# A change to a kernel

A Trainium2 kernel in raw Bass. Each change is traced through the code before it is run; then its result is given, and at the end why.

## The inputs

The reference program's inputs, by name, type and shape:

~~~text
x: float32 [8, 64, 512]
ctx_1024: float32 [8, 1601, 512]
mask_SxS2_ik0: int32 [64, 1601]
L0_xattn_Wq: float32 [512, 512]
L0_xattn_Wk: float32 [512, 512]
L0_xattn_Wv: float32 [512, 512]
L0_xattn_gru_wih: float32 [1536, 512]
L0_xattn_gru_whh: float32 [1536, 512]
L0_xattn_gru_bih: float32 [1536]
L0_xattn_gru_bhh: float32 [1536]
L0_xattn_slot_norm_w: float32 [512]
L0_xattn_input_norm_w: float32 [512]
L0_attn_ln_w: float32 [512]
L0_attn_ln_b: float32 [512]
L0_attn_A_log: float32 [512, 16]
L0_attn_B_mat: float32 [512, 16]
L0_attn_C_mat: float32 [512, 16]
L0_attn_D_vec: float32 [512]
L0_attn_out_w: float32 [512, 512]
L0_attn_out_b: float32 [512]
L0_attn_ln2_w: float32 [512]
L0_attn_ln2_b: float32 [512]
L0_attn_ffn1_w: float32 [2048, 512]
L0_attn_ffn1_b: float32 [2048]
L0_attn_ffn2_w: float32 [512, 2048]
L0_attn_ffn2_b: float32 [512]
L0_ffn_conv_w: float32 [512, 512, 3]
L0_ffn_conv_b: float32 [512]
L0_ffn_wqkv: float32 [1536, 512]
L0_ffn_bqkv: float32 [1536]
L0_ffn_wo: float32 [512, 512]
L0_ffn_bo: float32 [512]
L0_ffn_ln1_g: float32 [512]
L0_ffn_ln1_b: float32 [512]
L0_ffn_gate_w: float32 [512, 8]
L0_ffn_gate_b: float32 [8]
L0_ffn_w1: float32 [8, 512, 2048]
L0_ffn_b1: float32 [8, 2048]
L0_ffn_w2: float32 [8, 2048, 512]
L0_ffn_b2: float32 [8, 512]
L0_ffn_ln2_g: float32 [512]
L0_ffn_ln2_b: float32 [512]
L1_xattn_Wq: float32 [512, 512]
L1_xattn_bq: float32 [512]
L1_xattn_Wk: float32 [512, 512]
L1_xattn_bk: float32 [512]
L1_xattn_Wv: float32 [512, 512]
L1_xattn_bv: float32 [512]
L1_xattn_Wo: float32 [512, 512]
L1_xattn_bo: float32 [512]
L1_attn_Wq: float32 [512, 512]
L1_attn_bq: float32 [512]
L1_attn_Wk: float32 [512, 512]
L1_attn_bk: float32 [512]
L1_attn_Wv: float32 [512, 512]
L1_attn_bv: float32 [512]
L1_attn_Wo: float32 [512, 512]
L1_attn_bo: float32 [512]
L1_ffn_router_w: float32 [512, 8]
L1_ffn_w1: float32 [8, 512, 2048]
L1_ffn_w2: float32 [8, 2048, 512]
~~~

## The kernel

This version passes the check below. Parts that the changes do not touch are left out, as marked.

~~~python
import numpy as np
import concourse.bass as bass
from concourse import mybir
from contextlib import ExitStack, contextmanager
FP32, BF16, I32 = mybir.dt.float32, mybir.dt.bfloat16, mybir.dt.int32
FP32R = mybir.dt.float32r
ALU, ACT, AX = mybir.AluOpType, mybir.ActivationFunctionType, mybir.AxisListType
B, S, D = 8, 64, 512
T = B * S
P = 128
KC = D // P
M = 1601
# ... lines 13 to 16 left out
H, HD = 16, 32
G = H // KC
# ... lines 19 to 23 left out
MB = MP // 4
NEG = -1e30
AHEAD = 100
# ... lines 27 to 47 left out
SQ = ["ident", "ones_d", "ones", "blockmask", "causal", "earlier", "rot"]
class Marks:
    def __init__(self):
        self.at, self.per = {}, {}
# ... lines 52 to 60 left out
    def step(self, name=None, by=1):
        return self.load(self.own_key, name, by)
    def same(self, name, other=None):
        self.new.at[name] = self.new.at[other] if other else (self.own_key, self.count[self.own_key], self.inside)
    def done(self, name, back=0):
        key, n, loop = self.marks.at.get(name, (self.own_key, 1, None))
        per, reps = self.marks.per.get((loop, key), (0, 1))
        if loop is None:
            return self.sems[key], n
        if loop == self.inside:
            assert n - per * back >= 0, (name, n, per)
            return self.sems[key], n - per * back + self.i * per
        return self.sems[key], n + per * (reps - 1)
# ... lines 74 to 81 left out
        self.new.at[name] = (key, self.count[key], loop)
    def own(self):
        n = self.count.get(self.own_key, 0)
        if self.inside is not None:
            n = n + self.i * self.marks.per.get((self.inside, self.own_key), (0, 1))[0]
        return self.sems[self.own_key], n
    @contextmanager
    def loop(self, eng, name, reps):
        before = dict(self.count)
# ... lines 91 to 104 left out
def build(nc, marks, new, t, stages=(1, 2, 3, 4, 5, 6)):
    ctx = ExitStack()
    with ctx:
        address = {}
        def sb(name, shape, dt=FP32):
            address[name] = nc.sbuf_base
            return ctx.enter_context(nc.sbuf_tensor(name, shape, dt))
        def part(name, of, k=0, n=D):
            return nc.alloc_sbuf_tensor_at(name, [P, KC, n], FP32R, offset=address[of] + round(4 * k * KC * D))
        X = sb("X", [P, KC, T])
        TS = [sb(f"T{k}", [P, KC, T]) for k in range(6)]
# ... lines 116 to 126 left out
        C = {n: sq[:, k, :] for k, n in enumerate(SQ)}
# ... lines 128 to 134 left out
        rstd = sb("rstd", [P, T])
# ... lines 136 to 151 left out
        SLH, SLL = part("state_high", "RA", 2), part("state_low", "T1")
        SNH, SNL = part("update_high", "T5"), part("update_low", "PTs")
        SQ1 = nc.alloc_sbuf_tensor_at("squares1", [P, KC, T], FP32, offset=address["PTs"])
# ... lines 155 to 158 left out
        PS = ctx.enter_context(nc.psum_tensor("PS", [P, 8, 512], FP32))
        def v(name, c=0):
            k = VAT[name] + c
            return vec[:, k:k + 1]
# ... lines 163 to 166 left out
        def bank(k, n=512):
            return PS[:, k, 0:n]
# ... lines 169 to 185 left out
        slot, before, place = {}, {}, 0
# ... lines 187 to 204 left out
        def wt(name):
            return ring[slot[name]]
# ... lines 207 to 216 left out
        bank_reader = {}
        def linear_pe(pe, at, tag, terms, banks, outs, after=(), chunks=None):
            for due in at.last(*after):
                pe.wait_ge(*due)
            for n, oc in enumerate(outs):
# ... lines 222 to 224 left out
                for a, (w, x) in enumerate(terms):
                    if n == 0:
                        pe.wait_ge(*at.done(w))
                    for c in range(KC):
                        if chunks and n == 0 and a == 0:
                            pe.wait_ge(*at.done(f"{chunks}.{c}"))
                        mm = pe.matmul(bank(k), wt(w)[:, c, oc * P:(oc + 1) * P], x[:, c, :],
# ... lines 232 to 236 left out
        def linear_out(act, at, tag, banks, outs, op):
            for n, oc in enumerate(outs):
                act.wait_ge(*at.done(f"{tag}.{oc}"))
# ... lines 240 to 245 stand in the diff
            for c in range(KC):
                pe.wait_ge(*at.done(f"{tag}.square.{c}"))
# ... lines 248 to 291 stand in the diff
                    dve.tensor_scalar(y[:, c, :], y[:, c, :], v(b, c), None, ALU.add).then_inc(*at.step(f"{tag}.done.{c}"))
            at.same(f"{tag}.done")
        def triple(pe, ps, high, w, c, oc, xh, xl, start, stop):
# ... lines 295 to 298 left out
        SL, SN, UP, RG, ZG = TS[0], TS[1], TS[2], TS[3], TS[4]
        ss = PR[:, 0, :]
        A_ = PTs[:, :, :]
        UN = PR[:, 1, 2 * D:3 * D]
        asum = [kconv[:, :, :].rearrange("p c s -> p (c s)")[:, h * P:(h + 1) * P] for h in (0, 1)]
        stat = [misc[:, 16 * k:16 * k + 16] for k in range(4)]
        ssq = misc[:, 128:160].rearrange("p (u m) -> p u m", u=2)[:, :, 0:MT]
        rden = misc[:, 160:161]
        PAIRS = B // 2
        GATES = (0, 2, 1)
        GRU = [("whh0", "r", 0, True, False), ("wih0", "r", 0, False, True), ("whh2", "gh", 0, True, True),
               ("wih2", "gx", 4, True, True), ("whh1", "z", 0, True, False), ("wih1", "z", 0, False, True)]
        QP = PR[:, 1, D:2 * D].rearrange("p (c k) -> p c k", c=KC)
        CT1 = [[r[:, 0:KC * n0 * P].rearrange("p (c m) -> p c m", c=KC), r[:, KC * n0 * P:KC * MP].rearrange("p (c m) -> p c m", c=KC)]
               for r in (RA, RB)]
        CN0 = RC[:, 0:MT * D].rearrange("p (m d) -> p m d", d=D)
        CN1 = [TS[k // 4][:, k % 4, :] for k in range(12, 24)] + [PR[:, 1, 0:D]]
# ... lines 316 to 319 left out
        SPARE = [[pair(SN, 0), pair(SN, 1), pair(UP, 2), pair(UP, 3)],
                 [pair(SN, 0), pair(SN, 1), pair(SN, 2), pair(UP, 3)],
                 [pair(SN, 0), pair(SN, 1), pair(SN, 2), pair(SN, 3)]]
# ... lines 323 to 377 left out
        def s1_pe(pe, at):
            def merged(g):
                for kc in range(KC):
                    k = (7, 4)[kc % 2]
                    if bank_reader.get(k):
# ... lines 383 to 386 left out
                    for c in range(KC):
                        mm = pe.matmul(bank(k), wt("s1.wv")[:, c, kc * P:(kc + 1) * P], wt(f"s1.wih{g}")[:, c, :], start=(c == 0), stop=(c == KC - 1))
                    mm.then_inc(*at.step(f"s1.m{g}.{kc}"))
                    bank_reader[k] = f"s1.m{g}.{kc}.out"
                at.same(f"s1.wih{g}.used")
                at.same("s1.wv.used")
            def product(oc):
                if oc == 0:
                    pe.wait_ge(*at.done("s1.wq"))
                    pe.wait_ge(*at.done("s1.wk"))
                for c in range(KC):
# ... lines 398 to 411 stand in the diff
            for it in range(3):
                L = f"s1.{it}"
                def scores(b, h):
# ... lines 415 to 420 left out
                    for j in (0, 1):
                        pe.wait_ge(*at.done(bank_reader[2 * h + j]))
                        for c in range(KC):
                            for u in (0, 1):
                                mm = pe.matmul(PS[u * S:(u + 1) * S, 2 * h + j, 0:w], QP[:, c, u * S:(u + 1) * S],
# ... lines 426 to 428 left out
                def transposes(b, h):
# ... lines 430 to 437 left out
                    mm.then_inc(*at.step(f"{L}.T{h}.{b}"))
# ... lines 439 to 464 left out
                if it:
                    pe.wait_ge(*at.done(f"{L}.G"))
                for oc in range(KC):
                    if bank_reader.get(oc):
                        pe.wait_ge(*at.done(bank_reader[oc]))
                    for c in range(KC):
                        if oc == 0:
                            pe.wait_ge(*at.done(f"s1.{it - 1}.sl.{c}" if it else f"s1.ln.done.{c}"))
                            if it == 0:
                                pe.wait_ge(*at.done(f"s1.G.{c}.out"))
# ... lines 475 to 495 left out
                for k, (w, tag, banks, first, last) in enumerate(GRU):
                    xh, xl, ready = (SLH, SLL, "state") if w[:3] == "whh" else (SNH, SNL, "update")
                    pe.wait_ge(*at.done(f"{L}.{w}.low"))
                    for oc in range(KC):
                        if first and bank_reader.get(banks + oc):
                            pe.wait_ge(*at.done(bank_reader[banks + oc]))
                        for c in range(KC):
                            if oc == 0 and tag == "r":
                                pe.wait_ge(*at.done(f"{L}.{ready}.low{c}"))
# ... lines 505 to 511 left out
                    if last:
                        at.same(f"{L}.{w}.used")
                    else:
                        mm.then_inc(*at.step(f"{L}.{w}.used"))
        def s1_act(act, at):
            def product_out(oc):
                act.wait_ge(*at.done(f"s1.G.{oc}"))
                act.activation(wt("s1.0.G")[:, oc, :], bank(oc), ACT.Copy, scale=v("slot_w", oc)).then_inc(*at.step(f"s1.G.{oc}.out"))
            def merged_out(j, g):
                for kc in range(KC):
                    act.wait_ge(*at.done(f"s1.m{g}.{kc}"))
                    if j:
                        act.wait_ge(*at.done(f"s1.m{GATES[j - 1]}.stored"))
                    act.activation(SPARE[j][kc], bank((7, 4)[kc % 2]).rearrange("p (c k) -> p c k", c=KC), ACT.Copy,
                                   scale=v("in_w", kc)).then_inc(*at.step(f"s1.m{g}.{kc}.out"))
# ... lines 527 to 529 left out
            def q_out(L, oc):
                act.wait_ge(*at.done(f"{L}.q.{oc}"))
                act.activation(SN[:, oc, :], bank(oc), ACT.Copy, scale=inws[:, oc:oc + 1]).then_inc(*at.step(f"{L}.q.{oc}.out"))
# ... lines 533 to 538 left out
            def root(b):
                act.wait_ge(*at.done(f"s1.0.msq.{b}"))
                act.activation(ssq, ssq, ACT.Sqrt).then_inc(*at.step(f"s1.0.root.{b}"))
            act.activation(unread[:, :], C["ident"][:, 0:1], ACT.Sqrt).then_inc(*at.step())
            for c in range(KC):
# ... lines 544 to 551 stand in the diff
            act.dma_start(scratch[0], wt("s1.0.G")[:, :, :]).then_inc(*at.load("G_stored", "s1.G.stored"))
            for it in range(3):
                L = f"s1.{it}"
                if it:
                    act.activation(unread[:, :], C["ident"][:, 0:1], ACT.Sqrt).then_inc(*at.step())
                for c in range(KC):
                    act.wait_ge(*at.done(f"s1.{it - 1}.sl.{c}" if it else f"s1.ln.done.{c}"))
                    act.activation(SQ1[:, c, :], SL[:, c, :], ACT.Square).then_inc(*at.step(f"{L}.rms.square.{c}"))
# ... lines 560 to 562 left out
                act.wait_ge(*at.done(f"{L}.rms.var"))
                if it:
                    act.wait_ge(*at.done(f"s1.{it - 1}.qb.{PAIRS - 1}"))
                act.activation(rstd[:, :], bank(6), ACT.Sqrt, bias=v("eps6")).then_inc(*at.step(f"{L}.rms.root"))
# ... lines 567 to 573 left out
                def scores_out(b, h):
# ... lines 575 to 577 left out
                    if b:
                        act.wait_ge(*at.done(f"{L}.T{h}.{b - 1}"))
                    act.activation(ss[:, m0 * P:(m0 + mt) * P].rearrange("p (a m) -> p a m", a=2),
                                   PS[:, 2 * h:2 * h + 2, 0:w], ACT.Copy).then_inc(*at.step(f"{L}.S{h}.{b}.out"))
# ... lines 582 to 586 left out
                def updates_out(b):
# ... lines 588 to 590 left out
                    act.activation(pair(UP, b), bank(7).rearrange("p (c k) -> p c k", c=KC), ACT.Copy).then_inc(*at.step(f"{L}.ut.{b}"))
# ... lines 592 to 618 left out
                for c in range(KC):
                    act.activation(SNH[:, c, :], UP[:, c, :], ACT.Copy).then_inc(*at.step(f"{L}.update.high{c}"))
                high(2)
                for c in range(KC):
                    act.wait_ge(*at.done(f"{L}.r.{c}"))
                    act.activation(RG[:, c, :], bank(c), ACT.Sigmoid, bias=bsum[:, c:c + 1]).then_inc(*at.step(f"{L}.r.{c}.out"))
# ... lines 625 to 629 left out
                for c in range(KC):
                    act.wait_ge(*at.done(f"{L}.pre.{c}"))
                    act.activation(UP[:, c, :], UP[:, c, :], ACT.Tanh, bias=v("bih", 8 + c)).then_inc(*at.step(f"{L}.n.{c}"))
                if it == 2 and 2 in stages:
                    diagonals_act(act, at, range(DIAGS))
                for c in range(KC):
                    act.wait_ge(*at.done(f"{L}.z.{c}"))
                    act.activation(ZG[:, c, :], bank(c), ACT.Sigmoid, bias=bsum[:, 4 + c:5 + c]).then_inc(*at.step(f"{L}.z.{c}.out"))
# ... lines 638 to 649 left out
        def diagonals_act(act, at, which):
            act.wait_ge(*at.done("s2.response"))
            for n in which:
# ... lines 653 to 655 left out
                for j in range(g * LAGS, (g + 1) * LAGS):
                    act.activation(diag(c, j), C["ident"], ACT.Copy, scale=kconv[:, c, j:j + 1]).then_inc(*at.step(f"s2.diag.{c}.{g}"))
        def response_dve(dve, at):
            dve.wait_ge(*at.done("s2.powers"))
            dve.tensor_reduce(kconv[:, :, :].rearrange("p c j -> p j c"), pw, AX.X, ALU.add).then_inc(*at.step())
            dve.wait_ge(*at.own())
            dve.tensor_tensor(kconv[:, :, 0:1], kconv[:, :, 0:1], vec[:, VAT["D"]:VAT["D"] + 4].unsqueeze(2), ALU.add).then_inc(*at.step("s2.response"))
            dve.wait_ge(*at.own())
        def s1_dve(dve, at):
            dve.tensor_tensor(bsum[:, :], vec[:, VAT["bih"]:VAT["bih"] + 12], vec[:, VAT["bhh"]:VAT["bhh"] + 12], ALU.add)\
# ... lines 666 to 672 stand in the diff
                for m in range(m0, m0 + mt):
                    dve.wait_ge(*at.own())
                    dve.scalar_tensor_tensor(out=unused[2], in0=cn(1, m), scalar=1.0, in1=cn(1, m), op0=ALU.mult, op1=ALU.mult,
                                             accum_out=ssq[:, 1, m:m + 1]).then_inc(*at.step())
            def inverse_rms(b):
                dve.wait_ge(*at.done(f"s1.0.ssq.{b}"))
                dve.wait_ge(*at.own())
                dve.tensor_scalar(ssq, ssq, 1.0 / D, 1e-6, ALU.mult, ALU.add).then_inc(*at.step(f"s1.0.msq.{b}"))
                dve.wait_ge(*at.done(f"s1.0.root.{b}"))
                dve.reciprocal(RN[:, 2 * b:2 * b + 2, :], ssq).then_inc(*at.step())
# ... lines 683 to 688 left out
            def spread(a, mt):
                return a[:, 0:2 * mt].unsqueeze(2).broadcast_to([P, 2 * mt, S])
            for it in range(3):
# ... lines 692 to 694 left out
                dve.wait_ge(*at.done(f"{L}.rms.root"))
                dve.reciprocal(rstd[:, :], rstd[:, :]).then_inc(*at.step())
# ... lines 697 to 704 left out
                def shifted(b, h):
                    m0, mt = HALF[h]
                    x, mx = A_[:, m0:m0 + mt, :], stat[h]
                    dve.wait_ge(*at.done(f"{L}.T{h}.{b}"))
                    dve.tensor_tensor(x.rearrange("p m (u k) -> p m u k", u=2),
                                      PS[:, 4:6, :].rearrange("p a n -> p (a n)")[:, 0:mt * P].rearrange("p (m u k) -> p m u k", u=2, k=S),
                                      scale_of(b, h), ALU.mult).then_inc(*at.step(f"{L}.st{h}.{b}"))
                    dve.wait_ge(*at.own())
                    dve.tensor_reduce(mx[:, 0:2 * mt], grouped(x), AX.X, ALU.max).then_inc(*at.step())
                    dve.wait_ge(*at.own())
                    dve.tensor_tensor(grouped(x), grouped(x), spread(mx, mt), ALU.subtract).then_inc(*at.step(f"{L}.sub{h}.{b}"))
                def weights(b, h):
# ... lines 717 to 719 left out
                    dve.tensor_reduce(sm[:, 0:2 * mt], grouped(x), AX.X, ALU.add).then_inc(*at.step())
                    dve.wait_ge(*at.own())
                    dve.reciprocal(sm[:, 0:2 * mt], sm[:, 0:2 * mt]).then_inc(*at.step())
# ... lines 723 to 874 left out
        def expert_dve(dve, at, tag, w, raw):
            for k, x in enumerate(EXPERT):
                if k + 1 < len(EXPERT):
                    dve.wait_ge(*at.done(w(k + 1) + ".high"))
                    dve.tensor_tensor(ring_part[slot[w(k + 1)]][:, :, :], wt(w(k + 1))[:, :, :], high_at(k + 1)[:, :, :].bitcast(FP32),
                                      ALU.subtract).then_inc(*at.step(w(k + 1) + ".low"))
                if x[0] == "a":
                    s = int(x[1])
                    for oc in range(KC):
                        dve.wait_ge(*at.done(f"{tag}.h{s}.{oc}.out"))
                        dve.tensor_tensor(HL[s % 2][:, oc, :], raw[:, oc, :], HH[s % 2][:, oc, :].bitcast(FP32),
                                          ALU.subtract).then_inc(*at.step(f"{tag}.h{s}.{oc}.low"))
        def split_act(act, at, tag, x, ready):
            for c in range(KC):
                act.wait_ge(*at.done(f"{ready}.{c}"))
                act.activation(XH[:, c, :], x[:, c, :], ACT.Copy).then_inc(*at.step(f"{tag}.high{c}"))
        def split_dve(dve, at, tag, x):
            for c in range(KC):
                dve.wait_ge(*at.done(f"{tag}.high{c}"))
                dve.tensor_tensor(XL[:, c, :], x[:, c, :], XH[:, c, :].bitcast(FP32), ALU.subtract).then_inc(*at.step(f"{tag}.split"))
        abc = misc[:, 256:448].rearrange("p (a c n) -> p a c n", a=3, c=KC)
        R2, N2, Y2 = TS[0], TS[1], TS[2]
# ... lines 897 to 899 left out
        def s2_pool(pool, at):
            pool.wait_ge(*at.done("s2.decay"))
            pool.tensor_tensor(pw[:, 0], abc[:, 1], abc[:, 2], ALU.mult).then_inc(*at.step())
            for j in range(1, S):
                pool.wait_ge(*at.own())
                pool.tensor_tensor(pw[:, j], pw[:, j - 1], abc[:, 0], ALU.mult).then_inc(*at.step("s2.powers"))
            first_low_pool(pool, at, FFN)
        def s2_pe(pe, at):
            norm_pe(pe, at, "s2.ln", X, chunk_steps("x1.") if 1 in stages else ["x"])
            norm_pe(pe, at, "s2.ln1", R2, chunk_steps("s2.ln.done."))
            pe.wait_ge(*at.done("s2.ln1.done"))
# ... lines 911 to 922 left out
            norm_pe(pe, at, "s2.ln2", R2, chunk_steps("s2.out.", ".out"))
            for due in at.last("s2.split", *(f"s2.out.{c}.out" for c in range(KC))):
                pe.wait_ge(*due)
            expert_pe(pe, at, "s2.ffn", FFN, False)
            bank_reader.update({k: f"s2.ffn.h3.{k}.out" for k in range(4)})
            bank_reader.update({4 + k: f"s2.ffn.y{k}.out" for k in range(4)})
# ... lines 929 to 936 stand in the diff
                n = pe_from[c] * S
                act.activation(Y2[:, c, n:T], bank(c)[:, n:T], ACT.Silu).then_inc(*at.step())
# ... lines 939 to 945 stand in the diff
            if 1 not in stages:
                response_dve(dve, at)
            norm_dve(dve, at, "s2.ln", X, R2, xc=N2)
            dve.wait_ge(*at.own())
            norm_dve(dve, at, "s2.ln1", R2, N2, w="ln_w", b="ln_b", xc=N2)
            for c, b0, b1 in dve_shares:
                dve.tensor_scalar(Y2[:, c, b0 * S:b1 * S], N2[:, c, b0 * S:b1 * S], kconv[:, c, 0:1], None, ALU.mult).then_inc(*at.step("s2.conv"))
            for j in range(1, S):
                for c, b0, b1 in dve_shares:
                    dve.wait_ge(sems["vector_done"], at.count["vector_done"] - len(dve_shares) + 1)
                    dve.scalar_tensor_tensor(out=y[:, c, b0:b1, j:S], in0=xn[:, c, b0:b1, 0:S - j], scalar=kconv[:, c, j:j + 1],
                                                 in1=y[:, c, b0:b1, j:S], op0=ALU.mult, op1=ALU.add).then_inc(*at.step("s2.conv"))
# ... lines 958 to 965 left out
            for c in range(KC):
                dve.tensor_tensor(X[:, c, :], X[:, c, :], R2[:, c, :], ALU.add).then_inc(*at.step())
# ... lines 968 to 982 left out
        def attn_pool(pool, at, tag, K, ready):
# ... lines 984 to 988 left out
            for bp in range(1, NBP):
                if bp >= 2:
                    pool.wait_ge(*at.done(f"{tag}.S{bp - 2}"))
                for a in range(G):
                    pool.tensor_copy(KBD[bp % 2][a * HD:(a + 1) * HD, :, a * P:(a + 1) * P],
                                        K[a * HD:(a + 1) * HD, :, bp * P:(bp + 1) * P]).then_inc(*at.step(f"{tag}.kb{bp}"))
# ... lines 995 to 1107 left out
        X3, Q3, K3, V3, O3 = TS[1], TS[2], TS[3], TS[4], TS[0]
# ... lines 1109 to 1130 left out
        def gate_dve(dve, at, tag, bias):
# ... lines 1132 to 1147 left out
            dve.tensor_tensor(ga, ga, bc(gst[:, 4:8]), ALU.mult).then_inc(*at.step(f"{tag}.probs"))
# ... lines 1149 to 1156 left out
        def s3_pe(pe, at):
# ... lines 1158 to 1186 left out
            for x in range(E_):
# ... lines 1188 to 1190 left out
                mm = pe.matmul(bank(k), C["ident"][0:E_, x:x + 1].broadcast_to([E_, P]), gT, start=True, stop=True)
# ... lines 1192 to 1194 left out
            with at.loop(pe, "s3.loop", E_) as i:
                expert_pe(pe, at, "s3.moe", MOE, True)
            bank_reader.update({k: f"s3.moe.h3.{k}.out" for k in range(4)})
# ... lines 1198 to 1209 stand in the diff
            act.activation(gT, PS[0:E_, 1, :], ACT.Copy).then_inc(*at.step("s3.gT.out"))
            for x in range(E_):
                act.wait_ge(*at.done(f"s3.pb.{x}"))
# ... lines 1213 to 1219 stand in the diff
            dve.tensor_copy(XPAD[:, :, :, 1:S + 1].rearrange("p c b s -> p (c b) s"),
                                TS[0][:, :, :].rearrange("p c (b s) -> p (c b) s", s=S)).then_inc(*at.step("s3.padded"))
            values_dve(dve, at, "s3.v", V3, "bv3", (4, 5, 6, 7))
            attn_dve(dve, at, "s3.at", K3, [f"s3.k.{c}.out" for c in range(KC)], O3, C["blockmask"])
            for c in range(KC):
                dve.wait_ge(*at.done(f"s3.o.{c}"))
                dve.scalar_tensor_tensor(out=X3[:, c, :], in0=bank(c), scalar=v("bo3", c), in1=X3[:, c, :],
                                             op0=ALU.add, op1=ALU.add).then_inc(*at.step(f"s3.o.{c}.out"))
            dve.wait_ge(*at.own())
            norm_dve(dve, at, "s3.ln1", X3, X3, w="ln1_g", b="ln1_b", xc=X3)
            gate_dve(dve, at, "s3.g", True)
            split_dve(dve, at, "s3", X3)
            acc, tmp = TS[2], TS[3]
            dve.memset(acc[:, :, :], 0.0).then_inc(*at.step("s3.acc0"))
            dve.wait_ge(*at.done("s3.pb.7.out"))
            with at.loop(dve, "s3.loop", E_) as i:
                expert_dve(dve, at, "s3.moe", MOE, TS[0])
                for c in range(KC):
                    dve.wait_ge(*at.done(f"s3.moe.y{c}"))
                    dve.wait_ge(*at.own())
                    dve.scalar_tensor_tensor(out=tmp[:, c, :], in0=bank(4 + c), scalar=vec[:, bass.ds(i * 4 + (VAT["b2"] + c), 1)],
                                                 in1=PB[:, i, :], op0=ALU.add, op1=ALU.mult).then_inc(*at.step(f"s3.moe.y{c}.out"))
# ... lines 1242 to 1245 left out
            for c in range(KC):
                dve.tensor_tensor(X3[:, c, :], X3[:, c, :], acc[:, c, :], ALU.add).then_inc(*at.step(f"s3.x5.{c}"))
# ... lines 1248 to 1251 left out
            for c in range(KC):
                dve.tensor_tensor(X[:, c, :], X[:, c, :], acc[:, c, :], ALU.add).then_inc(*at.step(f"x3.{c}"))
# ... lines 1254 to 1270 left out
        SCALE = HD ** -0.5
# ... lines 1272 to 1292 left out
        def s4_pe(pe, at):
# ... lines 1294 to 1398 left out
            at.same("s4.wk.used", "s4.v3.3"); at.same("s4.wv.used", "s4.v3.3")
            bank_reader.update({k: f"s4.m3.1.{k // 2}" for k in range(4)})
            bank_reader.update({4: f"s4.t{BLOCKS - 2}.out", 5: f"s4.t{BLOCKS - 1}.out", 6: "s4.o3.out", 7: f"s4.t{BLOCKS - 3}.out"})
            linear_pe(pe, at, "s4.wo_", [("s4.wo", O4)], (0, 1, 2, 3), range(KC), ["s4.o3.out"])
        def turn_wait(eng, at, s):
            eng.wait_ge(*at.done(f"s4.t{s}"))
# ... lines 1405 to 1411 stand in the diff
            act.activation(W4["wk"][0][:, :, :], wt("s4.wk")[:, :, :], ACT.Copy).then_inc(*at.step("s4.wk.high"))
            linear_out(act, at, "s4.q", (0, 1, 2, 3), range(KC), lambda ps, c: act.activation(Q4[:, c, :], ps, ACT.Identity, bias=v("bq4", c)))
            act.wait_ge(*at.done("s4.wv"))
            act.activation(W4["wv"][0][:, :, :], wt("s4.wv")[:, :, :], ACT.Copy).then_inc(*at.step("s4.wv.high"))
            act.wait_ge(*at.done("s4.flag"))
            def exps(g, q):
                x = prob[2 * (g % 2) + q]
                act.wait_ge(*at.done(f"s4.m{g}.1.{q}"))
                act.activation(x, x, ACT.Exp, bias=least4[g % 2][q][:, 1:2], scale=-1.0,
                               accum_out=total4[g % 2][q]).then_inc(*at.step(f"s4.exp{g}.{q}"))
            def turn_out(s):
                to, of = turn_wait(act, at, s)
                act.activation(to, of, ACT.Copy).then_inc(*at.step(f"s4.t{s}.out"))
            with at.loop(act, "s4.loop", B) as b:
                for h in (0, 1):
# ... lines 1427 to 1429 left out
                    for n in range(8):
                        act.wait_ge(*at.done(f"s4.K{h}.{n}"))
                        act.activation(KT[:, n // 2, m0 * P + (n % 2) * w:m0 * P + (n % 2 + 1) * w], bank(n % 4, w),
                                           ACT.Identity, bias=v("bk4", n // 2)).then_inc(*at.step(f"s4.K{h}.{n}.out"))
                        if h == 0 and n >= KC:
                            act.wait_ge(*at.done("s4.ct1"))
                            act.wait_ge(*at.done("s4.V1", back=1))
                            act.activation(CH[1][:, n - KC, :], CT[1][:, n - KC, :], ACT.Copy).then_inc(*at.step(f"s4.high1.{n - KC}"))
# ... lines 1438 to 1447 left out
        def s4_dve(dve, at):
# ... lines 1449 to 1453 left out
            dve.tensor_scalar(maskneg[:, :], keep, -NEG, NEG, ALU.mult, ALU.add).then_inc(*at.step())
            dve.tensor_reduce(flag, keep, AX.X, ALU.max).then_inc(*at.step("s4.flag"))
            norm_dve(dve, at, "s4.ln", X, N4, xc=N4)
            for w in ("wk", "wv"):
                dve.wait_ge(*at.done(f"s4.{w}.high"))
                dve.tensor_tensor(W4[w][1][:, :, :], wt(f"s4.{w}")[:, :, :], W4[w][0][:, :, :].bitcast(FP32), ALU.subtract).then_inc(*at.step(f"s4.{w}.low"))
            for c in range(KC):
                dve.wait_ge(*at.done(f"s4.q.{c}.out"))
            def maxima(g, h, q):
# ... lines 1463 to 1467 left out
                cols = slice(2 * h * MB, 2 * (h + 1) * MB)
                dve.tensor_tensor_reduce(out=prob[2 * a + q][:, cols].rearrange("p (j m) -> p j m", m=MB),
                                         in0=PS[:, 2 * q:2 * q + 2, 0:MB], in1=maskneg[:, cols].rearrange("p (j m) -> p j m", m=MB),
                                         scale=-SCALE, scalar=least4[a][q][:, 0:1] if h else 3e38, op0=ALU.add, op1=ALU.min,
# ... lines 1472 to 1528 left out
        N5, Q5, K5, V5, O5 = TS[0], TS[1], TS[2], TS[3], TS[4]
        trig = RC[:, 4200:4200 + 2 * T].rearrange("p (a s) -> p a s", a=2)
        def rotate_pe(pe, at, tag, x, outs, banks):
            for c in range(KC):
# ... lines 1533 to 1535 left out
                pe.matmul(bank(banks[c]), C["rot"], x[:, c, :], start=True, stop=True).then_inc(*at.step(f"{tag}.{c}"))
                bank_reader[banks[c]] = f"{tag}.{c}.out"
        def rotate_dve(dve, at, tag, x, tmp, banks):
            for c in range(KC):
                dve.wait_ge(*at.done(f"{tag}.{c}"))
                dve.tensor_tensor(tmp[:, c, :], bank(banks[c]), trig[:, 1, :], ALU.mult).then_inc(*at.step(f"{tag}.{c}.out"))
                dve.tensor_tensor(x[:, c, :], x[:, c, :], trig[:, 0, :], ALU.mult).then_inc(*at.step())
                dve.wait_ge(*at.own())
                dve.tensor_tensor(x[:, c, :], x[:, c, :], tmp[:, c, :], ALU.add).then_inc(*at.step(f"{tag}.done"))
        def s5_pool(pool, at):
# ... lines 1546 to 1550 left out
            attn_pool(pool, at, "s5.at", K5, ["s5.kr.done"])
        def s5_pe(pe, at):
            norm_pe(pe, at, "s5.ln", X, chunk_steps("s4.wo_.", ".out") if 4 in stages else ["x"])
            linear_pe(pe, at, "s5.q", [("s5.wq", N5)], (0, 1, 2, 3), range(KC), chunks="s5.ln.done")
            linear_pe(pe, at, "s5.k", [("s5.wk", N5)], (4, 5, 6, 7), range(KC))
            rotate_pe(pe, at, "s5.qr", Q5, [f"s5.q.{c}.out" for c in range(KC)], (0, 1, 2, 3))
            rotate_pe(pe, at, "s5.kr", K5, [f"s5.k.{c}.out" for c in range(KC)], (4, 5, 6, 7))
            values_pe(pe, at, "s5.v", "s5.wv", N5, (0, 1, 2, 3))
# ... lines 1559 to 1565 stand in the diff
        def s5_dve(dve, at):
            norm_dve(dve, at, "s5.ln", X, N5, xc=N5)
            dve.wait_ge(*at.done("trig"))
            rotate_dve(dve, at, "s5.qr", Q5, TS[4], (0, 1, 2, 3))
            rotate_dve(dve, at, "s5.kr", K5, TS[5], (4, 5, 6, 7))
            values_dve(dve, at, "s5.v", V5, "bv5", (0, 1, 2, 3))
            attn_dve(dve, at, "s5.at", K5, ["s5.kr.done"], O5, C["causal"])
            for c in range(KC):
                dve.wait_ge(*at.done(f"s5.o.{c}"))
                dve.scalar_tensor_tensor(out=X[:, c, :], in0=bank(c), scalar=v("bo5", c), in1=X[:, c, :],
                                             op0=ALU.add, op1=ALU.add).then_inc(*at.step(f"s5.o.{c}.out"))
            at.same("x5", "s5.o.3.out")
        N6, XT, SEL, SELG, SELT, EIN = TS[0], TS[1], TS[2], TS[3], TS[4], TS[5]
# ... lines 1579 to 1585 left out
        def s6_pe(pe, at):
# ... lines 1587 to 1661 left out
            rd = {0: "s6.h2.out", 1: "s6.h3.out", 2: "s6.ht2.out", 3: "s6.ht3.out"}
            for dc in range(KC):
                pe.wait_ge(*at.done(rd[dc]))
                for j in range(4):
# ... lines 1666 to 1672 stand in the diff
                act.activation(EIN[:, dc, :], bank(dc), ACT.Copy).then_inc(*at.step(f"s6.ein{dc}.out"))
            for j in range(4):
                act.wait_ge(*at.done(f"s6.selt{j}"))
                act.activation(SELT[:, j, :], bank(4 + j), ACT.Copy).then_inc(*at.step(f"s6.selt{j}.out"))
# ... lines 1677 to 1680 left out
        def s6_dve(dve, at):
            norm_dve(dve, at, "s6.ln", X, N6, xc=N6)
# ... lines 1683 to 1689 left out
            dve.tensor_reduce(gate6, ga, AX.X, ALU.max).then_inc(*at.step())
# ... lines 1691 to 1693 left out
            dve.scalar_tensor_tensor(out=val, in0=val, scalar=-128.0, in1=iota_e, op0=ALU.mult, op1=ALU.add).then_inc(*at.step())
            dve.wait_ge(*at.own())
            dve.tensor_reduce(idx6, val, AX.X, ALU.min).then_inc(*at.step())
# ... lines 1697 to 1699 left out
            dve.tensor_tensor(val, PS[:, 1, 0:32].rearrange("p (a e) -> p a e", e=E_), oh, ALU.mult).then_inc(*at.step("s6.pos.out"))
            dve.wait_ge(*at.own())
            dve.tensor_reduce(pos6, val, AX.X, ALU.add).then_inc(*at.step())
            dve.wait_ge(*at.own())
            dve.tensor_scalar(over6, pos6, float(CAP), 16384.0, ALU.is_ge, ALU.mult).then_inc(*at.step())
            dve.tensor_scalar(slot6, idx6, float(CAP), 128.0 * CAP, ALU.mult, ALU.add).then_inc(*at.step())
# ... lines 1706 to 1713 left out
            for tt in range(4):
                dve.tensor_scalar(SELG[:, tt, :], SEL[:, tt, :], gate6[:, tt:tt + 1], None, ALU.mult).then_inc(*at.step("s6.sel"))
# ... lines 1716 to 1729 left out
        def _(sync):
# ... lines 1731 to 1733 left out
            for name, tile in order:
# ... lines 1735 to 1739 left out
                if tile is not None:
                    if before[name]:
                        sync.wait_ge(*at.done(before[name] + ".used"))
                    if before[name] == "s1.0.G":
                        sync.wait_ge(*at.done("s1.G.stored"))
# ... lines 1745 to 1774 left out
            sync.dma_start(t["out"], X[:, :, :]).then_inc(*at.load("out_stored", "stored"))
# ... lines 1776 to 1784 left out
                if s in stages:
                    part(pool, at)
        @block.scalar
# ... lines 1788 to 1794 stand in the diff
        @block.tensor
        def _(pe):
            at = Steps(sems, "tensor_done", marks, new)
            bank_reader.clear()
            pe.wait_ge(*at.done("x"))
            pe.matmul(bank(7, 1), C["ident"], C["ident"][:, 0:1], start=True, stop=True).then_inc(*at.step(by=AHEAD))
# ... lines 1801 to 1804 left out
        def _(dve):
            at = Steps(sems, "vector_done", marks, new)
            dve.wait_ge(*at.done("x"))
            dve.tensor_copy(idb[:, :], C["ident"]).then_inc(*at.step("idb", AHEAD))
# ... lines 1809 to 1814 left out
def layout(i):
# ... lines 1816 to 1836 left out
    eps = {"eps5": np.full((P, 1), 1e-5, np.float32), "eps6": np.full((P, 1), 1e-6, np.float32)}
# ... lines 1838 to 1880 left out
~~~

## The check

Each version is built for the chip and then run in the instruction-level simulator with its race detector on. The run must end, and the outputs must be finite and agree with the reference within bounds. A version can fail by a data race, a semaphore race, a deadlock, NaN or inf, wrong values, a read of memory that it has not written, or a refusal by the build. The simulator fills memory that was never written with NaN and refuses most reads of bytes that still belong to an earlier tile. The race detector takes semaphore waits and drains, with what follows from them, as order. Queue order serves between TensorE's matmuls and transposes, except in the row-tile case below; on another engine it does not order a compute instruction's write after an earlier compute instruction's read, whatever the distance. It also counts as data races, when nothing orders them, two engines on one PSUM bank and 32-partition quadrant, reads included; two matmuls from different row tiles of one tiling mode into one bank and quadrant; and two Pool instructions in which different Q7 cores both read or both write the same 16 partitions, the cores being counted from each operand's start partition. A wait on an engine's compute instruction covers its earlier compute instructions. Most reads of SBUF or PSUM bytes last written under another tensor's name are refused, padding included.

## Change 1, to the kernel above

~~~diff
--- before.py
+++ after.py
@@ -240,6 +240,8 @@
                 op(bank(banks[n % len(banks)]), oc).then_inc(*at.step(f"{tag}.{oc}.out"))
         def chunk_steps(name, suffix=""):
             return [f"{name}{c}{suffix}" for c in range(KC)]
+        NTG = T // P
+        MEAN, RSTD = rstd[:, 0:P], rstd[:, P:2 * P]
         def norm_var(pe, at, tag, squared):
             if bank_reader.get(6):
                 pe.wait_ge(*at.done(bank_reader[6]))
@@ -248,44 +250,67 @@
                 mm = pe.matmul(bank(6), C["ones_d"], squared[:, c, :], start=(c == 0), stop=(c == KC - 1))
             mm.then_inc(*at.step(f"{tag}.var"))
             bank_reader[6] = f"{tag}.root"
-        def norm_pe(pe, at, tag, x, after, centred=True):
-            if centred:
-                if bank_reader.get(7):
-                    pe.wait_ge(*at.done(bank_reader[7]))
-                for c in range(KC):
-                    if c < len(after):
-                        pe.wait_ge(*at.done(after[c]))
-                    mm = pe.matmul(bank(7), C["ones_d"], x[:, c, :], start=(c == 0), stop=(c == KC - 1))
-                mm.then_inc(*at.step(f"{tag}.mean"))
-                bank_reader[7] = f"{tag}.centred.{KC - 1}"
-            norm_var(pe, at, tag, TS[5])
-        def norm_act(act, at, tag, x, eps, after=(), centred=True, xc=None):
-            xc = xc if centred else x
+        def token_sums(pe, at, done, x, ready, cols):
+            for c in range(KC):
+                if c < len(ready):
+                    pe.wait_ge(*at.done(ready[c]))
+                for u in range(NTG):
+                    mm = pe.matmul(PS[u * HD:(u + 1) * HD, 6, cols], C["ones_d"][:, 0:HD], x[:, c, u * P:(u + 1) * P],
+                                   start=(c == 0), stop=(c == KC - 1))
+            mm.then_inc(*at.step(done))
+        def spread(k0):
+            return PS[:, k0:k0 + NTG, 3 * P:4 * P]
+        def by_group(a):
+            return a.rearrange("p (u t) -> p u t", u=NTG)
+        def spread_pe(pe, at, done, ready, x, k0):
+            pe.wait_ge(*at.done(ready))
+            for u in range(NTG):
+                r = slice(u * HD, (u + 1) * HD)
+                mm = pe.matmul(PS[:, k0 + u, 3 * P:4 * P], C["ident"][r, u * HD:u * HD + 1].broadcast_to([HD, P]), x[r, :], start=True, stop=True)
+            mm.then_inc(*at.step(done))
+        def norm_mean(pe, at, tag, x, after, k0=0):
+            if bank_reader.get(6):
+                pe.wait_ge(*at.done(bank_reader[6]))
+            token_sums(pe, at, f"{tag}.mean", x, after, slice(0, P))
+            for k in range(k0, k0 + NTG):
+                if k != 6 and bank_reader.get(k):
+                    pe.wait_ge(*at.done(bank_reader[k]))
+            spread_pe(pe, at, f"{tag}.mean.all", f"{tag}.mean.out", MEAN, k0)
+        def norm_squares(pe, at, tag, squared):
+            token_sums(pe, at, f"{tag}.var", squared, [f"{tag}.square.{c}" for c in range(KC)], slice(P, 2 * P))
+            bank_reader[6] = f"{tag}.root"
+        def norm_scale(pe, at, tag, k0=0):
+            pe.wait_ge(*at.done(f"{tag}.centred.{KC - 1}"))
+            spread_pe(pe, at, f"{tag}.scale", f"{tag}.inverse", RSTD, k0)
+            bank_reader.update({k0 + u: f"{tag}.done" for u in range(NTG)})
+        def norm_pe(pe, at, tag, x, after):
+            norm_mean(pe, at, tag, x, after)
+            norm_squares(pe, at, tag, TS[5])
+            norm_scale(pe, at, tag)
+        def norm_root(act, at, tag, eps):
+            act.wait_ge(*at.done(f"{tag}.var"))
+            act.activation(RSTD, PS[:, 6, P:2 * P], ACT.Sqrt, bias=v(eps)).then_inc(*at.step(f"{tag}.root"))
+        def norm_act(act, at, tag, eps, xc):
             act.activation(unread[:, :], C["ident"][:, 0:1], ACT.Sqrt).then_inc(*at.step())
             for c in range(KC):
-                if c < len(after):
-                    act.wait_ge(*at.done(after[c]))
-                if centred:
-                    act.wait_ge(*at.done(f"{tag}.centred.{c}"))
+                act.wait_ge(*at.done(f"{tag}.centred.{c}"))
                 act.activation(TS[5][:, c, :], xc[:, c, :], ACT.Square).then_inc(*at.step(f"{tag}.square.{c}"))
-            act.wait_ge(*at.done(f"{tag}.var"))
-            act.activation(rstd[:, :], bank(6), ACT.Sqrt, bias=v(eps)).then_inc(*at.step(f"{tag}.root"))
-        def norm_dve(dve, at, tag, x, y, w=None, b=None, centred=True, xc=None):
-            if centred:
-                dve.wait_ge(*at.done(f"{tag}.mean"))
-                for c in range(KC):
-                    dve.tensor_tensor(xc[:, c, :], x[:, c, :], bank(7), ALU.subtract).then_inc(*at.step(f"{tag}.centred.{c}"))
-            else:
-                xc = x
+            norm_root(act, at, tag, eps)
+        def norm_dve(dve, at, tag, x, y, w=None, b=None, xc=None, k0=0):
+            dve.wait_ge(*at.done(f"{tag}.mean"))
+            dve.tensor_copy(MEAN, PS[:, 6, 0:P]).then_inc(*at.step(f"{tag}.mean.out"))
+            dve.wait_ge(*at.done(f"{tag}.mean.all"))
+            for c in range(KC):
+                dve.tensor_tensor(by_group(xc[:, c, :]), by_group(x[:, c, :]), spread(k0), ALU.subtract).then_inc(*at.step(f"{tag}.centred.{c}"))
             dve.wait_ge(*at.done(f"{tag}.root"))
-            dve.reciprocal(rstd[:, :], rstd[:, :]).then_inc(*at.step())
-            dve.wait_ge(*at.own())
+            dve.reciprocal(RSTD, RSTD).then_inc(*at.step(f"{tag}.inverse"))
+            dve.wait_ge(*at.done(f"{tag}.scale"))
             for c in range(KC):
                 if w:
-                    op = dve.scalar_tensor_tensor(out=y[:, c, :], in0=xc[:, c, :], scalar=v(w, c), in1=rstd[:, :],
+                    op = dve.scalar_tensor_tensor(out=by_group(y[:, c, :]), in0=by_group(xc[:, c, :]), scalar=v(w, c), in1=spread(k0),
                                                     op0=ALU.mult, op1=ALU.mult)
                 else:
-                    op = dve.tensor_tensor(y[:, c, :], xc[:, c, :], rstd[:, :], ALU.mult)
+                    op = dve.tensor_tensor(by_group(y[:, c, :]), by_group(xc[:, c, :]), spread(k0), ALU.mult)
                 op.then_inc(*at.step(f"{tag}.done.{c}"))
                 if b:
                     dve.wait_ge(*at.own())
@@ -398,14 +423,12 @@
                     mm = pe.matmul(bank(oc), wt("s1.wq")[:, c, oc * P:(oc + 1) * P], wt("s1.wk")[:, c, :], start=(c == 0), stop=(c == KC - 1))
                 mm.then_inc(*at.step(f"s1.G.{oc}"))
                 bank_reader[oc] = f"s1.G.{oc}.out"
-            for c in range(KC):
-                mm = pe.matmul(bank(7), C["ones_d"], X[:, c, :], start=(c == 0), stop=(c == KC - 1))
-            mm.then_inc(*at.step("s1.ln.mean"))
-            bank_reader[7] = f"s1.ln.centred.{KC - 1}"
+            norm_mean(pe, at, "s1.ln", X, [], 4)
             product(0)
             product(1)
-            norm_var(pe, at, "s1.ln", SQ1)
+            norm_squares(pe, at, "s1.ln", SQ1)
             product(2)
+            norm_scale(pe, at, "s1.ln", 4)
             product(3)
             at.same("s1.wq.used")
             at.same("s1.wk.used")
@@ -544,8 +567,7 @@
                 act.wait_ge(*at.done(f"s1.ln.centred.{c}"))
                 act.activation(SQ1[:, c, :], SN[:, c, :], ACT.Square).then_inc(*at.step(f"s1.ln.square.{c}"))
             product_out(0)
-            act.wait_ge(*at.done("s1.ln.var"))
-            act.activation(rstd[:, :], bank(6), ACT.Sqrt, bias=v("eps5")).then_inc(*at.step("s1.ln.root"))
+            norm_root(act, at, "s1.ln", "eps5")
             for oc in (1, 2, 3):
                 product_out(oc)
             act.wait_ge(*at.own())
@@ -666,7 +688,7 @@
                 .then_inc(*at.step("s1.bsum"))
             dve.tensor_scalar(inws[:, :], vec[:, VAT["in_w"]:VAT["in_w"] + 4], D ** -0.5, None, ALU.mult)\
                 .then_inc(*at.step("s1.inws"))
-            norm_dve(dve, at, "s1.ln", X, SL, xc=SN)
+            norm_dve(dve, at, "s1.ln", X, SL, xc=SN, k0=4)
             def squares(b, h):
                 m0, mt = HALF[h]
                 dve.wait_ge(*at.done(f"s1.0.cn{h}.1.{b}"))
@@ -929,8 +951,8 @@
         def s2_act(act, at):
             if 1 not in stages:
                 diagonals_act(act, at, range(DIAGS))
-            norm_act(act, at, "s2.ln", X, "eps5", xc=N2)
-            norm_act(act, at, "s2.ln1", R2, "eps5", xc=N2)
+            norm_act(act, at, "s2.ln", "eps5", N2)
+            norm_act(act, at, "s2.ln1", "eps5", N2)
             diagonals_act(act, at, range(DIAGS, len(lag_groups)))
             for c in CONV_PE:
                 act.wait_ge(*at.done(f"s2.lags.{c}.{S // LAGS - 1}"))
@@ -939,7 +961,7 @@
             act.wait_ge(*at.done("s2.conv"))
             for c, b0, b1 in dve_shares:
                 act.activation(Y2[:, c, b0 * S:b1 * S], Y2[:, c, b0 * S:b1 * S], ACT.Silu).then_inc(*at.step("s2.silu"))
-            norm_act(act, at, "s2.ln2", R2, "eps5", xc=N2)
+            norm_act(act, at, "s2.ln2", "eps5", N2)
             split_act(act, at, "s2", N2, "s2.ln2.done")
             expert_act(act, at, "s2.ffn", FFN, ACT.Gelu, lambda k: v("ffn1_b", k), TS[3], False)
         def s2_dve(dve, at):
@@ -1198,12 +1220,12 @@
             bank_reader.update({4 + k: f"s3.moe.y{k}.out" for k in range(4)})
             norm_pe(pe, at, "s3.ln2", X3, chunk_steps("s3.x5."))
         def s3_act(act, at):
-            norm_act(act, at, "s3.ln", X, "eps5", xc=TS[0])
+            norm_act(act, at, "s3.ln", "eps5", TS[0])
             linear_out(act, at, "s3.cv", (0, 1, 2, 3), range(KC), lambda ps, c: act.activation(X3[:, c, :], ps, ACT.Identity, bias=v("conv_b", c)))
             linear_out(act, at, "s3.q", (4, 5, 6, 7), range(KC), lambda ps, c: act.activation(Q3[:, c, :], ps, ACT.Identity, bias=v("bqkv", c)))
             linear_out(act, at, "s3.k", (0, 1, 2, 3), range(KC), lambda ps, c: act.activation(K3[:, c, :], ps, ACT.Identity, bias=v("bqkv", 4 + c)))
             attn_act(act, at, "s3.at")
-            norm_act(act, at, "s3.ln1", X3, "eps5", xc=X3)
+            norm_act(act, at, "s3.ln1", "eps5", X3)
             split_act(act, at, "s3", X3, "s3.ln1.done")
             gate_act(act, at, "s3.g")
             act.wait_ge(*at.done("s3.gT"))
@@ -1213,7 +1235,7 @@
                 act.activation(PB[:, x, :], bank(2 + x % 2), ACT.Copy).then_inc(*at.step(f"s3.pb.{x}.out"))
             with at.loop(act, "s3.loop", E_) as i:
                 expert_act(act, at, "s3.moe", MOE, ACT.Relu, lambda k: vec[:, bass.ds(i * 16 + (VAT["b1"] + k), 1)], TS[0], True)
-            norm_act(act, at, "s3.ln2", X3, "eps5", xc=X3)
+            norm_act(act, at, "s3.ln2", "eps5", X3)
         def s3_dve(dve, at):
             norm_dve(dve, at, "s3.ln", X, TS[0], xc=TS[0])
             dve.wait_ge(*at.own())
@@ -1405,7 +1427,7 @@
             n = TG[s % (2 * NG) // 2][1]
             return turned[s % 4][:, 0:n, :], PS[:, TBANK[s % 3], 0:n * P].rearrange("p (m q) -> p m q", q=P)
         def s4_act(act, at):
-            norm_act(act, at, "s4.ln", X, "eps5", xc=TS[0])
+            norm_act(act, at, "s4.ln", "eps5", TS[0])
             act.wait_ge(*at.done("s4.wk"))
             if before_wk_high:
                 act.wait_ge(*at.done(before_wk_high + ".used"))
@@ -1559,7 +1581,7 @@
             attn_pe(pe, at, "s5.at", Q5, V5, ["s5.qr.done"] + [f"s5.v.{c}.out" for c in range(4)])
             linear_pe(pe, at, "s5.o", [("s5.wo", O5)], (0, 1, 2, 3), range(KC), ["s5.at.O3.out"])
         def s5_act(act, at):
-            norm_act(act, at, "s5.ln", X, "eps5", xc=N5)
+            norm_act(act, at, "s5.ln", "eps5", N5)
             linear_out(act, at, "s5.q", (0, 1, 2, 3), range(KC), lambda ps, c: act.activation(Q5[:, c, :], ps, ACT.Identity, bias=v("bq5", c)))
             linear_out(act, at, "s5.k", (4, 5, 6, 7), range(KC), lambda ps, c: act.activation(K5[:, c, :], ps, ACT.Identity, bias=v("bk5", c)))
             attn_act(act, at, "s5.at")
@@ -1666,7 +1688,7 @@
                     mm = pe.matmul(bank(dc), YS[:, j, dc * P:(dc + 1) * P], SELT[:, j, :], start=(j == 0), stop=(j == 3))
                 mm.then_inc(*at.step(f"s6.out{dc}"))
         def s6_act(act, at):
-            norm_act(act, at, "s6.ln", X, "eps5", xc=N6)
+            norm_act(act, at, "s6.ln", "eps5", N6)
             gate_act(act, at, "s6.g")
             for dc in range(KC):
                 act.wait_ge(*at.done(f"s6.ein{dc}"))
@@ -1788,7 +1810,7 @@
         def _(act):
             at = Steps(sems, "scalar_done", marks, new)
             act.wait_ge(*at.done("x"))
-            act.activation(rstd[:, 0:1], C["ident"][:, 0:1], ACT.Copy).then_inc(*at.step(by=AHEAD))
+            act.activation(rstd[:, 2 * P:2 * P + 1], C["ident"][:, 0:1], ACT.Copy).then_inc(*at.step(by=AHEAD))
             for s, part in ((1, s1_act), (2, s2_act), (3, s3_act), (4, s4_act), (5, s5_act), (6, s6_act)):
                 if s in stages:
                     part(act, at)
~~~

### Trace

1. The hunks in order.
 - Hunk 1: `NTG = T // P` = 512 // 128 = 4; `MEAN`, `RSTD` are columns 0:128 and 128:256 of `rstd` [128, 512].
 - Hunk 2: the norm helpers are rewritten. Per-token sums go to PSUM bank 6, columns 0:128 (mean) and 128:256 (variance), with token group u on partitions 32u to 32u+31. `spread_pe` broadcasts into columns 384:512 of banks k0..k0+3.
 - Hunk 3: s1 PE uses k0 = 4, interleaved with `product(0..3)`.
 - Hunk 4: s1 ACT calls `norm_root`. Hunk 5: s1 DVE passes k0=4.
 - Other hunks: `norm_act` signatures; the first ACT write moves to `rstd` column 256.

2. Shape of `token_sums`. `PS[u*32:(u+1)*32, 6, cols]` is 32 partitions by 128 columns. The stationary operand is `C["ones_d"][:, 0:32]`, K = 128, M = 32; the moving operand is `x[:, c, u*128:(u+1)*128]`. The output partition starts 0, 32, 64, 96 are column tiles, which the Trainium skill's TensorE page allows. All four share row start 0 with K = 128, so they are column tiles in different quadrants and not different row tiles. Each output row holds the mean over D for 128 tokens, provided `ones_d` carries 1/D, as the old use with all 128 columns implies.

3. Accumulation bits. For u = 0..3 the groups are interleaved over c. Does start at u=1 clear u=0's bits? The Trainium skill's PSUM page says the zero region is the bank times the quadrants written, and M = 32 covers one quadrant, so the four groups are independent. The variance sums start in columns 128:256 of bank 6 after the mean sums have stopped; clearing bits leaves the mean data intact. Closed.

4. `spread_pe` shape. `C["ident"][r, 32u:32u+1].broadcast_to([32, 128])` is the stationary operand with K = 32: row 32u is one, the others zero. Moving `x[r, :]` is MEAN rows 32u..32u+31, [32, 128]. The output is [128, 128] = row 32u of MEAN on every partition. The value is right. The row starts are 0, 32, 64, 96: four row tiles. Their outputs go to banks k0+0..k0+3, so row tiles use distinct banks. For k0=4 the banks are 4, 5, 6, 7; for k0=0 they are 0 to 3. An existing line, `C["ident"][0:E_, x:x + 1].broadcast_to([E_, P])`, uses the same stationary form.

5. Does a row tile conflict with other matmuls in flight in the same bank? For k0=4, u=2 writes bank 6 columns 384:512 with a K=32 tile at row 64, after `token_sums` wrote bank 6 with K=128 tiles. The mean spread waits for `s1.ln.mean.out`, a DVE instruction that itself waited for `s1.ln.mean`, so the sums are complete. Next, `norm_squares` writes bank 6 columns 128:256: it waits on `s1.ln.square.{c}`, each after `centred.c` on DVE, itself after `mean.all`. Ordered against the spread.

6. Readers against writers in bank 6 with k0=4. `centred.c` on DVE reads `spread(4)`, which includes bank 6. `norm_squares` begins c=0 once `square.0` is done, which needs only `centred.0`. The loop then emits the four c=0 matmuls into bank 6 across all four quadrants while DVE may be executing `centred.1`, `centred.2` or `centred.3`, each reading `PS[:, 4:8, 384:512]`, bank 6 included. Is there a wait? The chain is `token_sums(..., [f"{tag}.square.{c}" ...], slice(P, 2*P))`, with a wait only on `square.0` before c=0. In `norm_scale` the wait on `centred.{KC-1}` comes later, after the squares. `norm_mean` waits for nothing from centred.

7. Is something between them closing it? On PE, between `norm_mean` and `norm_squares` stand `product(0)` and `product(1)`. Their printed waits are `s1.wq`, `s1.wk` at oc 0, with no wait on `centred`. The head of `product` has no left-out lines, since the loop runs straight to the matmul. Products take time but time is not order to the detector. On ACT, the loop waits `centred.c` then squares into SQ1; `square.0` follows `centred.0` only. The left-out lines 538 to 544 lie before that loop; the printed hunk shows `for c in range(KC)`, the wait on `centred.{c}`, and the square. So `square.0` implies `centred.0` done and, on DVE, earlier instructions; it does not imply `centred.1` to `centred.3`.

8. Does the detector count different columns? The check says two engines on one PSUM bank and 32-partition quadrant count as a data race, reads included. The Trainium skill's PSUM page says disjoint columns of one bank still collide. The sums write columns 128:256 of bank 6, all quadrants; DVE reads columns 384:512 of bank 6, all quadrants. Nothing orders the c=0 squares against `centred.1`. For k0=0, `spread` covers banks 0 to 3, so the question arises only in s1.

9. The remaining s1 accesses. `norm_root` reads bank 6 on ACT after `.var`, whose squares cover all `square.c`, hence all `centred.c`, so DVE is idle on PSUM. `norm_scale` waits for `inverse`, after `root`, so its bank 6 write follows ACT's read. `product_out(0)` reads bank 0, disjoint. After `norm_scale`, `product(3)` writes bank 3, no clash.

10. k0=0 callers. `norm_mean` waits `bank_reader` for 0 to 3 before the spread; PE writes of bank 6 sit apart from DVE's `centred` reads in 0 to 3. `MEAN` is rewritten by DVE while the earlier norm's spread matmul read it: `.mean.all` of the earlier norm was waited on by DVE. `RSTD` is written by ACT after the earlier `.scale`; the later `.var` follows DVE work that waited on it. Bank 6's next use waits for `.root`; mean reads were done before. In iteration 0 of s1, `rstd[:, :]` is overwritten by `rms.root` after `ln.done`, which followed `scale`. Closed.

11. Startup write: `rstd[:, 256:257]` is outside MEAN and RSTD, so DVE's first MEAN write does not meet ACT's. `by_group` views split 512 into 4 × 128 and match `spread`'s [128, 4, 128]. `scalar_tensor_tensor` takes one PSUM tensor, legal for VectorE.

12. Forecast. Shapes, values and accumulation hold. The fault is in s1: bank 6 serves as both a spread bank (k0=4, u=2) and the variance bank, and the variance matmuls for c=0 wait only for `square.0` while DVE's `centred.1` to `centred.3` still read bank 6. That missing order does not depend on schedule, since the detector works from waits, and it comes in the first norm of the kernel. A data race is expected.

Verdict before the run: it fails with a data race (chance of passing: 6 in 100).

### Result

The version failed with a data race.

~~~text
PsumBankConflict: PSUM bank conflict (core 0): PE WRITE(PS) and the earlier DVE READ(PS) both use PSUM bank 6, partitions 0-31, and nothing orders them: the earlier instruction is DVE instruction #8 and engine PE is only synchronized with DVE instructions through #5.
Prior Instruction I-8622 : DVE TensorTensor out=[dt.float32@T1_set+1536:[[2048, 128], [1, 512]]] in=[dt.float32@X_set+1536:[[2048, 128], [1, 512]], dt.float32@PS_set+2432:[[4096, 128], [512, 4], [1, 128]]] op=AluOpType.subtract  update:S[vector_done]++1
Current Instruction I-2628 :  PE Matmult wait:S[scalar_done]>=102 out=[dt.float32@PS_set+3200:[[4096, 32], [1, 128]]] in=[dt.float32@squares1_72_set:[[2048, 128], [1, 128]], dt.float32@sq_set+128:[[896, 128], [1, 32]]] start_tensor_calc=True stop_tensor_calc=False tile_size=(128, 32) tile_position=(0, 0) 
~~~

## Trying a fix

Steps 6 to 8 found it: PE's Matmult into `PS`, bank 6, from `squares1`, carries only `scalar_done` >= 102, the wait on `square.0`. That reaches DVE #5, while `centred` instruction #8 still reads bank 6. `norm_squares` must follow `s1.ln.centred.3`; callers with k0=0 spread outside bank 6.

~~~diff
--- before.py
+++ after.py
@@ -427,4 +427,5 @@
             product(0)
             product(1)
+            pe.wait_ge(*at.done(f"s1.ln.centred.{KC - 1}"))
             norm_squares(pe, at, "s1.ln", SQ1)
             product(2)
~~~

The wait on the last centring covers DVE's earlier ones, so every read of the mean spread in bank 6 precedes the variance sums. No cycle arises: centring needs only `mean.all`, which PE has already issued. No count or space changes. What remains is a second fault behind the first, in left-out lines that use banks 0 to 3 after a norm, or in later stages. The printed waits on `bank_reader` speak against it, so a pass is likely. Chance of passing: 83 in 100.

The patched version passed the check.

The run confirms that the wait is enough in the simulator, and no second fault showed; the patched version was not run on a chip. The patch cures the fault. Each centring reads all four spread banks, so the order is no more than this layout needs. What it gives up is the overlap of the variance sums for c = 0 to 2 with the later centrings. The printed k0=0 callers need no such wait.

## Why change 1 failed

The rule that decides the case comes from the check and from the Trainium skill's PSUM page: two engines meet on a bank and a quadrant, not on columns, and reads count. Before the change the mean stood in `bank(7)` and the variance sums went to `bank(6)`, so centring and the variance sums never shared a bank.

A chip is exposed too: the PSUM page has a TensorE write beside a VectorE read raise `PSUM_COLLISION` and return wrong data. Overlap on a chip was not run.

The trace in hindsight. The forecast was right, and steps 6 to 8 decided it.

A false statement stands in step 7: "The left-out lines 538 to 544 lie before that loop". Left out there are lines 533 to 538; the lines between them and 544, among them `root(b)` and the loop head, are printed. Nor does the hunk show `for c in range(KC)`, as step 7 says; that line stands in the kernel listing, just before the hunk's first line. The verdict rests on neither.

The failing run settles that different columns of one bank still count, as step 8 held, and `tile_size=(128, 32)` confirms step 2's column tiles.

To carry over. When a change spreads a broadcast over several PSUM banks, list all banks it covers and check each use that an engine other than the reader makes of them in the same quadrants, at any column, for an order against every read: a use that comes after must be ordered, by waits or drains, after the last read, not just the first chunk's.
